# A change to a kernel

A Trainium2 kernel in raw Bass. Each change is traced through the code before it is run; then its result is given, and at the end why.

## The inputs

From the reference program:

~~~python
kernel_name = 'mk_recurrent_d4_jaxref_r8_984bf0'
~~~

The reference program's inputs, by name, type and shape:

~~~text
L0_attn_x: float32 [1, 2048, 128]
L0_attn_Wq: float32 [128, 128]
L0_attn_bq: float32 [128]
L0_attn_Wk: float32 [128, 128]
L0_attn_bk: float32 [128]
L0_attn_Wv: float32 [128, 128]
L0_attn_bv: float32 [128]
L0_attn_Wo: float32 [128, 128]
L0_attn_bo: float32 [128]
L0_ffn_weight: float32 [128, 128]
L0_ffn_aux_weight1: float32 [128, 128]
L0_ffn_aux_weight2: float32 [128, 128]
L0_ffn_bias: float32 [128]
L1_attn_Wq: float32 [128, 128]
L1_attn_bq: float32 [128]
L1_attn_Wk: float32 [128, 128]
L1_attn_bk: float32 [128]
L1_attn_Wv: float32 [128, 128]
L1_attn_bv: float32 [128]
L1_ffn_router_weight: float32 [32, 128]
L1_ffn_e_score_bias: float32 [32]
L1_ffn_gate_up_proj: float32 [32, 128, 128]
L1_ffn_down_proj: float32 [32, 128, 64]
L1_ffn_shared_gate_w: float32 [128, 128]
L1_ffn_shared_up_w: float32 [128, 128]
L1_ffn_shared_down_w: float32 [128, 128]
L2_attn_W_qkv: float32 [384, 128]
L2_attn_b_qkv: float32 [384]
L2_ffn_Wg: float32 [128, 24]
L2_ffn_W1: float32 [24, 128, 512]
L2_ffn_b1: float32 [24, 512]
L2_ffn_W2: float32 [24, 512, 128]
L2_ffn_b2: float32 [24, 128]
L2_ffn_ln_hid_w: float32 [4, 512]
L2_ffn_ln_hid_b: float32 [4, 512]
L2_ffn_ln_out_w: float32 [128]
L2_ffn_ln_out_b: float32 [128]
L3_attn_qw: float32 [128, 128]
L3_attn_kw: float32 [128, 128]
L3_attn_vw: float32 [128, 128]
L3_attn_ow: float32 [128, 128]
L3_ffn_Wr: float32 [128, 8]
L3_ffn_br: float32 [8]
L3_ffn_W1: float32 [8, 128, 512]
L3_ffn_b1: float32 [8, 512]
L3_ffn_W2: float32 [8, 512, 128]
L3_ffn_b2: float32 [8, 128]
~~~

## The kernel

This version passes the check below. Parts that the changes do not touch are left out, as marked.

~~~python
from contextlib import ExitStack
import concourse.bass as bass
import numpy as np
from concourse import mybir
F32, BF16, I32 = mybir.dt.float32, mybir.dt.bfloat16, mybir.dt.int32
ALU, ACT, AX = mybir.AluOpType, mybir.ActivationFunctionType, mybir.AxisListType
T = 2048
D = 128
P = 128
NT = T // P
BLK = 512
NB = T // BLK
TPB = BLK // P
HEADS = 16
HD = D // HEADS
PARTS = 3
STK = PARTS * PARTS * HD
VW = 32
# ... lines 19 to 28 left out
        self.engine, self.sem, self.n = engine, sem, 0
# ... lines 30 to 33 left out
class Stage:
# ... lines 35 to 43 left out
    def sb(self, name, shape, dt=F32):
        return self.ctx.enter_context(self.nc.sbuf_tensor(f"{self.tag}_{name}", list(shape), dt))
    def ps(self, name, shape, dt=F32):
        return self.ctx.enter_context(self.nc.psum_tensor(f"{self.tag}_{name}", list(shape), dt))
    def sem(self, name):
        sem = self.nc.alloc_semaphore(f"{self.tag}_{name}")
# ... lines 50 to 56 left out
    for _ in range(3):
# ... lines 58 to 84 left out
def norm(nc, K, layer, loads=()):
    with Stage(nc, f"norm{layer}") as S:
        stats, mv = K.stats, S.sb("mv", [P, NT, 2])
        var, rstd, tmp = S.sb("var", [P, NT]), S.sb("rstd", [P, NT]), S.sb("tmp", [P, NT])
        pT = S.ps("pT", [P, 2, BLK])
        order, normed, turned, kept = (S.sem(n) for n in ("order", "normed", "turned", "kept"))
        block = S.block()
        @block.sync
        def _(sp):
            for dst, src, sem in loads:
                sp.dma_start(dst, src).then_inc(sem, 16)
        @block.scalar
        def _(act):
            for c in range(NB):
                act.wait_ge(turned, c + 1)
                act.activation(K.xnT[:, c * BLK:(c + 1) * BLK], pT[:, c % 2, :], ACT.Copy).then_inc(kept, 1)
        @block.vector
        def _(dve):
            chain = Chain(dve, order)
            if layer == 0:
                for t in range(NT):
                    last = dve.bn_stats(stats[:, t, :], K.x[:, t, :])
                chain(last)
            for t in range(NT):
                last = dve.bn_aggr(mv[:, t, :], stats[:, t, :])
            chain(last)
            chain(dve.tensor_scalar(var[:, :], mv[:, :, 1], LN_EPS, None, ALU.add))
            rsqrt(dve, chain, rstd[:, :], var[:, :], tmp[:, :])
            for t in range(NT):
                dve.tensor_scalar(K.xn[:, t, :], K.x[:, t, :], mv[:, t, 0:1], rstd[:, t:t + 1],
                                  ALU.subtract, ALU.mult).then_inc(normed, 1)
        @block.tensor
        def _(pe):
            for t in range(NT):
                if t % TPB == 0 and t >= 2 * TPB:
                    pe.wait_ge(kept, t // TPB - 1)
                pe.wait_ge(normed, t + 1)
                mm = pe.transpose(pT[:, t // TPB % 2, t % TPB * P:(t % TPB + 1) * P], K.xn[:, t, :], K.ident[:, :])
                if t % TPB == TPB - 1:
                    mm.then_inc(turned, 1)
class Top1Routing:
    def __init__(self, nc, K, S, logits_bank, places_bank):
        E, SH = L3_E, [P, NT, L3_E]
        self.K = K
        self.raw, self.shifted, self.gates, self.hit, self.cand, self.chosen, self.base, self.count, self.through = (
            S.sb(n, SH) for n in ("raw", "shifted", "gates", "hit", "cand", "chosen", "base", "count", "through"))
        self.ones_of = S.sb("ones_of", SH, BF16)
        self.none, self.total, self.idx, self.slot = (S.sb(n, [P, NT]) for n in ("none", "total", "idx", "slot"))
        self.fills, self.tiles_of, self.end, self.start = (
            S.sb("fills", [P, E, NT]), S.sb("tiles_of", [P, E]), S.sb("end", [P, E]), S.sb("start", [P, E]))
        self.behind, self.expert = S.sb("behind", [P, L3_TILES, E]), S.sb("expert", [P, L3_TILES])
        self.routed, self.exp_ready, self.exped, self.order, self.picked, self.located, self.counted = (
            S.sem(f"route_{n}") for n in ("routed", "exp_ready", "exped", "order", "picked", "located", "counted"))
# ... lines 138 to 156 left out
    def dve_step(self, dve, i):
        K, E, SH = self.K, L3_E, [P, NT, L3_E]
# ... lines 159 to 186 left out
        if i == 3:
            dve.wait_ge(self.located, 1)
            chain(dve.tensor_copy(self.count[:, :, :], self.counts))
            for e in range(E):
                last = dve.tensor_tensor_scan(self.through[:, :, e], self.count[:, :, e], self.none[:, :], 0.0,
# ... lines 192 to 218 left out
def head_projections(nc, K, layer, wq, wk, wv, bq=None, bk=None, bv=None, rope=None, loads=()):
    with Stage(nc, f"proj{layer}") as S:
# ... lines 221 to 223 left out
        parts = [[S.sb(f"part{w}{a}", [P, T], BF16) for a in range(PARTS)] for w in range(2)]
# ... lines 225 to 230 left out
        (projected, vproj, taken, vkept, scaled_q, order, whole, hi, r1, mid, lo, stored) = (
            S.sem(n) for n in ("projected", "vproj", "taken", "vkept", "scaled_q", "order", "whole", "hi", "r1", "mid",
# ... lines 233 to 241 left out
        def _(sp):
            if rope:
                sp.wait_ge(K.rope_loaded, 32)
            for dst, src, sem in loads:
                sp.dma_start(dst, src).then_inc(sem, 16)
            for w in range(2):
                for a, done in enumerate((hi, mid, lo)):
                    sp.wait_ge(done, NB * (w + 1))
                    sp.dma_start(K.parts[w][:, a, :, :], parts[w][a][:, :]).then_inc(stored, 16)
            sp.wait_ge(stored, 16 * 2 * PARTS)
        @block.tensor
        def _(pe):
# ... lines 254 to 256 left out
            for n in range(N):
                w, b = divmod(n, NB)
                cols = slice(b * BLK, (b + 1) * BLK)
# ... lines 260 to 283 left out
        def _(act):
# ... lines 285 to 291 left out
            for n in range(N + 1):
                w, b = divmod(n, NB)
                cols = slice(b * BLK, (b + 1) * BLK)
                if n < N and not rope:
# ... lines 296 to 298 left out
                    act.activation(full[:, n % 4, :], pq[:, n % 4, :], ACT.Identity, bias=(bias[:, :], bk)[w],
                                   scale=scale if w == 0 else 1.0).then_inc(taken, 1)
                if n < N:
                    act.wait_ge(whole, n + 1)
                    act.activation(parts[w][0][:, cols], full[:, n % 4, :], ACT.Copy).then_inc(hi, 1)
# ... lines 304 to 310 left out
            if rope:
                for c in range(NB):
                    act.wait_ge(vproj, c + 1)
                    act.activation(*v_block(c), ACT.Copy).then_inc(vkept, 1)
        @block.vector
        def _(dve):
            chain = Chain(dve, order)
            dve.wait_ge(K.weights_loaded, WEIGHT_LOADS)
            if rope:
                dve.wait_ge(K.rope_loaded, 32)
            def turn(n):
                w, b = divmod(n, NB)
                cols = slice(b * BLK, (b + 1) * BLK)
                dve.wait_ge(projected, n + 1)
                chain(dve.tensor_tensor(swp[:, n % 2, :], ps_swap[:, n % 2, :], rope[3][:, cols], ALU.mult))
                if n >= 4:
                    dve.wait_ge(hi, n - 3)
                chain(dve.tensor_tensor(full[:, n % 4, :], pq[:, n % 4, :], rope[2][:, cols], ALU.mult))
                dve.tensor_tensor(full[:, n % 4, :], full[:, n % 4, :], swp[:, n % 2, :], ALU.add).then_inc(whole, 1)
            if rope:
                turn(0)
            for n in range(N + 1):
                if rope and n + 1 < N:
                    turn(n + 1)
                if n < N:
                    w, b = divmod(n, NB)
                    dve.wait_ge(hi, n + 1)
                    if n >= 4:
                        dve.wait_ge(lo, n - 3)
                    dve.tensor_tensor(rest[:, n % 4, :], full[:, n % 4, :], parts[w][0][:, b * BLK:(b + 1) * BLK],
                                      ALU.subtract).then_inc(r1, 1)
                if n >= 1:
                    w, b = divmod(n - 1, NB)
                    cols = slice(b * BLK, (b + 1) * BLK)
                    dve.wait_ge(mid, n)
                    dve.tensor_tensor(parts[w][2][:, cols], rest[:, (n - 1) % 4, :], parts[w][1][:, cols],
                                      ALU.subtract).then_inc(lo, 1)
                if rope:
                    for i, at in enumerate(ROUTE_AT):
                        if at == n:
                            routing.dve_step(dve, i)
            if not rope:
                for c in range(NB):
                    dve.wait_ge(vproj, c + 1)
                    dst, src = v_block(c)
                    dve.tensor_tensor(dst, src, bv.unsqueeze(1).broadcast_to([P, TPB, D]), ALU.add).then_inc(vkept, 1)
def causal_plan(causal):
# ... lines 358 to 405 stand in the diff
                               "used", "ot_kept", "zeroed"))
        v_preset = S.sem("v_preset")
        ones_set = [S.sem(f"ones_set{i}") for i in range(ROUND)]
# ... lines 409 to 415 stand in the diff
            with engine.Fori(start // ROUND, LOOPED // ROUND) as p:
                for c in range(ROUND):
                    one_head(p, c)
            for h in range(LOOPED, HEADS):
# ... lines 420 to 425 stand in the diff
                h = ROUND * p + c
                for r in range(PARTS):
                    rows = slice(r * PARTS * HD, (r + 1) * PARTS * HD)
                    sp.dma_start(qs[c % ROUND][rows, :], K.parts[0][h].rearrange("a d t -> (a d) t"))\
# ... lines 430 to 452 stand in the diff
        def _(pool):
            def take_v(p, c):
                h = ROUND * p + c
                if not isinstance(h, int) or h >= ROUND:
                    pool.wait_ge(ot_stored[c % ROUND], 16 * NB * (p + c // ROUND))
                pool.tensor_copy(vh[c % ROUND][:, :, 0:HD], K.v[:, :, bass.ds(h * HD, HD)]).then_inc(v_in, 1)
            def one_head(p, c):
                h = ROUND * p + c
                if exists(p, c + 1):
                    pool.wait_ge(used, NT * h + 2)
                    take_v(p, c + 1)
                pool.wait_ge(ot_kept, h + 2)
                for b in range(NB):
                    pool.dma_start(K.head_out[h, :, b * BLK:(b + 1) * BLK], ot[c][b * 32:b * 32 + HD + 1, :])\
                        .then_inc(ot_stored[c], 16)
            for i in range(1, ROUND):
                pool.memset(ks[i][64:96, :], 1.0).then_inc(ones_set[i], 1)
                pool.wait_ge(ones_set[i], 1)
            for i in range(ROUND):
                pool.memset(vh[i][:, :, HD:VW], 0.0).then_inc(zeroed, 1)
            pool.wait_ge(zeroed, ROUND)
            for i in range(ROUND):
                pool.memset(vh[i][:, :, HD:HD + 1], 1.0).then_inc(v_preset, 1)
            pool.wait_ge(v_preset, ROUND)
            take_v(0, 0)
            if scatter:
                scatter.start(pool)
            every_head(pool, one_head, start=ROUND)
            if scatter:
                scatter.finish(pool)
            for c in range(ROUND):
# ... lines 484 to 593 stand in the diff
                dve.wait_ge(splitting, 4 * g + 3)
                dve.tensor_copy(max_parts[:, 1, :], left[:, :]).then_inc(splitting, 1)
                dve.wait_ge(splitting, 4 * g + 4)
                dve.tensor_tensor(max_parts[:, 2, :], left[:, :], max_parts[:, 1, :], ALU.subtract).then_inc(split, 1)
            def one_head(p, c):
                h = ROUND * p + c
# ... lines 600 to 608 stand in the diff
            dve.memset(max_parts[:, PARTS:, :], 0.0)
# ... lines 610 to 619 stand in the diff
        sums, den = S.sb("sums", [P, T]), S.sb("den", [P, T])
        h1, h2 = S.sb("h1", [P, T]), S.sb("h2", [P, T])
        biased = S.sb("biased", [P, NB, TPB, D])
        pH, pR = S.ps("pH", [P, NB, BLK]), S.ps("pR", [P, NB, BLK])
        (loaded, inverted, scaled, ffn, ffn_kept, rows, b_kept, tanhed, gated, order) = (S.sem(n) for n in (
            "loaded", "inverted", "scaled", "ffn", "ffn_kept", "rows", "b_kept", "tanhed", "gated", "order"))
        block = S.block()
        tiles = [slice(c * TPB, (c + 1) * TPB) for c in range(NB)]
        @block.sync
        def _(sp):
            sp.dma_start(den[:, :], K.head_out[:, HD:HD + 1, :].broadcast_to([HEADS, HD, T])).then_inc(loaded, 16)
            sp.wait_ge(loaded, 16)
            sp.dma_start(sums[:, :], K.head_out[:, 0:HD, :]).then_inc(loaded, 16)
            sp.wait_ge(loaded, 32)
        @block.vector
        def _(dve):
            chain = Chain(dve, order)
            def row_of(name):
                return K.row[name][:, :].unsqueeze(1).broadcast_to([P, TPB, D])
            def rows_in(c):
                return pR[:, c, :].rearrange("p (t d) -> p t d", d=D)
            dve.wait_ge(loaded, 16)
            for c in range(NB):
                cols = slice(c * BLK, (c + 1) * BLK)
                dve.reciprocal(den[:, cols], den[:, cols]).then_inc(inverted, 1)
            for c in range(NB):
                dve.wait_ge(rows, c + 1)
                dve.tensor_tensor(biased[:, c], rows_in(c), row_of("L0_ffn_bias"), ALU.add).then_inc(b_kept, 1)
            for c in range(NB):
                cols = slice(c * BLK, (c + 1) * BLK)
                dve.wait_ge(inverted, c + 1)
                dve.wait_ge(loaded, 32)
                dve.tensor_tensor(sums[:, cols], sums[:, cols], den[:, cols], ALU.mult).then_inc(scaled, 1)
            for c in range(NB):
                dve.wait_ge(rows, NB + c + 1)
# ... lines 655 to 674 left out
        def _(pe):
            def to_rows(c, feature_major, w):
# ... lines 677 to 679 left out
                mm.then_inc(rows, 1)
# ... lines 681 to 696 left out
class Top6Routing:
    def __init__(self, nc, K, A, S):
        E = L1_E
        self.K, self.A = K, A
        self.shifted, self.gates, self.score, self.mask, self.hit = (
            S.sb(n, [P, NT, E]) for n in ("shifted", "gates", "score", "mask", "hit"))
        self.mx, self.total = S.sb("mx", [P, NT]), S.sb("total", [P, NT])
        self.top, self.place = S.sb("top", [P, NT, 8]), S.sb("place", [P, NT, 8])
        self.place_u = S.sb("place_u", [P, NT, 8], mybir.dt.uint32)
        self.parts = S.sb("parts", [P, NT, PARTS, E], BF16)
# ... lines 707 to 712 left out
    def make_selection(self, act):
        act.wait_ge(self.sel_in, 16)
        act.activation(self.K.sel[:, :], self.sel_f[:, :], ACT.Copy).then_inc(self.sel_made, 1)
# ... lines 716 to 720 left out
    def pe_turn(self, pe, banks):
        pe.wait_ge(self.split, 1)
# ... lines 723 to 727 left out
    def act_exp(self, act):
        act.wait_ge(self.exp_ready, 1)
        act.activation(self.gates[:, :, :], self.shifted[:, :, :], ACT.Exp).then_inc(self.exped, 1)
# ... lines 731 to 735 left out
    def dve_step(self, dve, i, bank):
        K, E = self.K, L1_E
        shape = [P, NT, E]
        gates, total, mask, hit, parts = self.gates[:, :, :], self.total[:, :], self.mask[:, :, :], self.hit[:, :, :], \
# ... lines 740 to 749 left out
        if i == 1:
            dve.wait_ge(self.exped, 1)
# ... lines 752 to 756 left out
        if i == 2:
            for t in range(NT):
                last = dve.max(self.top[:, t, :], self.score[:, t, :])
            chain(last)
        if i == 3:
            for t in range(NT):
                last = dve.max_index(self.place_u[:, t, :], self.top[:, t, :], self.score[:, t, :])
# ... lines 764 to 779 left out
        if i == 12:
# ... lines 781 to 783 left out
            dve.tensor_tensor(parts[:, :, 2, :], hit, parts[:, :, 1, :], ALU.subtract).then_inc(self.split, 1)
def attention_row_sums(nc, K, A, layer, wq, wk, wv, bq, bk, bv):
    scale = float(np.float32(1.0) / np.sqrt(np.float32(D)))
    with Stage(nc, f"rowsum{layer}") as S:
        qT, kT = S.sb("qT", [P, T]), S.sb("kT", [P, T])
        probs = S.sb("probs", [P, 2, T])
        row_max, neg, zero_neg = S.sb("row_max", [P, NT]), S.sb("neg", [P, NT]), S.sb("zero_neg", [P, NT])
        den, zero_p = K.row_den, K.row_zero
        pS = [S.ps(f"pS{n}", [P, T]) for n in range(2)]
        (projected, kept, vproj, vkept, scored, maxed, exped, order) = (
            S.sem(n) for n in ("projected", "kept", "vproj", "vkept", "scored", "maxed", "exped", "order"))
# ... lines 795 to 803 left out
        def _(pe):
# ... lines 805 to 817 left out
            for i in range(NT):
# ... lines 819 to 822 left out
                hi = (i + 1) * P
                for b in range(-(-hi // BLK)):
                    c0, c1 = b * BLK, min((b + 1) * BLK, hi)
                    diag = c1 == hi
# ... lines 827 to 835 left out
        def _(act):
# ... lines 837 to 841 left out
            for i in range(NT):
# ... lines 843 to 846 left out
                hi = (i + 1) * P
# ... lines 848 to 877 left out
class SingleHeadAttention:
    def __init__(self, nc, K, S, wq, wk, wv, bq, bk, bv):
        self.nc, self.K = nc, K
# ... lines 881 to 889 left out
        self.before = [sum(self.groups[:i]) for i in range(NT + 1)]
    def room(self, S):
        self.probs = [S.sb(f"probs{n}", [P, T]) for n in range(2)]
        self.probsT = S.sb("probsT", [P, 2, NT, P])
        self.pS, self.pT, self.pO = S.ps("pS", [P, NB, BLK]), S.ps("pT", [P, 2, BLK]), S.ps("pO", [P, BLK])
# ... lines 895 to 912 left out
    def pe_step(self, pe, i, lo, hi):
        K = self.K
        def scores(i):
            if i >= 1:
                pe.wait_ge(self.exped, i)
            end = (i + 1) * P
            for b in range(-(-end // BLK)):
                w = min(BLK, end - b * BLK)
                diag = b == i // TPB
# ... lines 922 to 926 left out
        def turn(i):
            pe.wait_ge(self.exped, i + 1)
            for c in range(self.groups[i]):
                n = self.before[i] + c
                if n >= 2:
                    pe.wait_ge(self.turn_kept, n - 1)
                for j in range(c * TPB, min(i + 1, (c + 1) * TPB)):
                    mm = pe.transpose(self.pT[:, n % 2, j % TPB * P:(j % TPB + 1) * P],
                                      self.probs[i % 2][:, j * P:(j + 1) * P], K.ident[:, :])
                mm.then_inc(self.turned, 1)
# ... lines 937 to 1096 left out
LOOP_EXPERTS = 4
# ... lines 1098 to 1100 left out
    lo, hi = tiles
# ... lines 1102 to 1109 left out
        weight, slot, held = S.sb("weight", [P, 2, NT]), S.sb("slot", [P, 2, NT]), S.sb("held", [P, 2, NT])
        place = S.sb("place", [P, 2, NT])
        attention.room(S)
        consts_in, routed, exp_ready, exped, order, picked, located, placed, combined, scattered = (
            S.sem(n) for n in ("consts_in", "routed", "exp_ready", "exped", "order", "picked", "located", "placed",
                               "combined", "scattered"))
# ... lines 1116 to 1212 left out
def expert_pass(nc, K, tag, src, weights, bias, width_in, width_out, dst, resident=None):
    F = width_in // P
    R = L2_HALF
    with Stage(nc, tag) as S:
        rows = [S.sb(f"rows{j}", [R, 2, width_in]) for j in range(LOOP_EXPERTS)]
# ... lines 1218 to 1223 left out
        rows_in, w_in, bias_in, stored = ([S.sem(f"{n}{j}") for j in range(LOOP_EXPERTS)]
                                          for n in ("rows_in", "w_in", "bias_in", "stored"))
# ... lines 1226 to 1261 left out
            def turn(l, first, k):
                n = LOOP_HALVES * l + k
                if k % 2 == 0:
                    pe.wait_ge(rows_in[k // 2], 16 * (l + 1))
                if not first or k >= 2:
                    pe.wait_ge(turn_kept, n - 1)
                for f in range(F):
                    mm = pe.transpose(pT[:, k % 2, f * R:(f + 1) * R], rows[k // 2][:, k % 2, f * P:(f + 1) * P],
                                      K.ident[0:R, 0:R])
                mm.then_inc(turned, 1)
# ... lines 1272 to 1316 left out
def combine_top2(nc, K, A, last, attention, tiles):
    W = D if last else L2_H
    G = 1 if last else L2_GROUPS
    src = K.y_slots if last else K.h_slots
    RING = 2 * TPB
    with Stage(nc, f"combine{int(last)}") as S:
# ... lines 1323 to 1329 left out
        loaded, weighed, taken, order, normed, rectified, gated = (S.sem(n) for n in (
# ... lines 1331 to 1333 left out
        lo, hi = tiles
        steps = list(range(lo, hi + 1))
        places = [steps[len(steps) * k // (2 * NB):len(steps) * (k + 1) // (2 * NB)] for k in range(2 * NB)]
# ... lines 1337 to 1373 left out
        def _(dve):
# ... lines 1375 to 1385 left out
            for c in range(NB):
# ... lines 1387 to 1398 left out
                for t in group:
                    dve.wait_ge(taken, t + 1)
                    end = dve.bn_stats(stats[:, t, :], mixed[:, t % RING, :])
# ... lines 1402 to 1404 left out
                for t in group:
                    end = dve.bn_aggr(mv[:, t, :], stats[:, t, :])
# ... lines 1407 to 1411 left out
                for t in group:
                    m = mixed[:, t % RING, :]
                    end = dve.scalar_tensor_tensor(m, m, mv[:, t, 0:1], ln_w[:, g, :], ALU.subtract, ALU.mult)
# ... lines 1415 to 1448 left out
def layer2(nc, K, A):
    with Stage(nc, "single") as S:
        attention = SingleHeadAttention(nc, K, S, K.w["L2_Wq"], K.w["L2_Wk"], K.w["L2_Wv"], K.col["L2_bq"],
                                        K.col["L2_bk"], K.row["L2_bv"])
        with Stage(nc, "first") as first:
            w1, w1_in = first.sb("w1", [D, L2_E, 1, L2_H]), first.sem("w1_in")
            loads = [(w1[:, e:e + LOOP_EXPERTS], A["L2_W1"][:, e:e + LOOP_EXPERTS], w1_in)
# ... lines 1456 to 1465 left out
class Top1Scatter:
    def __init__(self, nc, K):
        self.K, self.scattered = K, nc.alloc_semaphore("scattered3")
# ... lines 1469 to 1476 left out
def experts_top1(nc, K, out):
    LAST = L3_TILES - 1
    with Stage(nc, "experts3") as S:
        rows, rowsT = [S.sb(f"rows{n}", [P, D]) for n in range(2)], S.sb("rowsT", [P, 2, P])
# ... lines 1481 to 1490 left out
        rows_in, stored = ([S.sem(f"{n}{k}") for k in range(2)] for n in ("rows_in", "stored"))
# ... lines 1492 to 1496 left out
        pS = [pT[:, 0, :], pT[:, 1, :], pH[:, 0, :], pH[:, 1, :]]
# ... lines 1498 to 1512 left out
        def _(sp):
            def load(i, n):
# ... lines 1515 to 1539 left out
        def _(pe):
            def turn(i, n):
                if reused(i):
                    pe.wait_ge(turn_kept, 2 * i + n - 1)
                pe.wait_ge(rows_in[n], 16 * (i + 1))
                pe.transpose(pT[:, n, 0:P], rows[n][:, :], K.ident[:, :]).then_inc(turned, 1)
            def open_tile(i, n):
# ... lines 1547 to 1550 left out
                pe.matmul(pH[:, n, :], rowsT[:, n, :], K.w1_3[:, e, :], start=True, stop=True).then_inc(opened, 1)
# ... lines 1552 to 1575 left out
            pe.wait_ge(K.l3_loaded, L3_LOADS)
# ... lines 1577 to 1589 left out
        def _(act):
            def keep_turned(i, n):
# ... lines 1592 to 1594 left out
                act.activation(rowsT[:, n, :], pT[:, n, 0:P], ACT.Copy).then_inc(turn_kept, 1)
# ... lines 1596 to 1613 left out
        def _(dve):
            def add_bias(i, n):
# ... lines 1616 to 1619 left out
                dve.tensor_tensor(inner[:, n, :], pH[:, n, :], K.b1_3[:, e, :], ALU.add).then_inc(biased, 1)
            def body(i, n):
# ... lines 1622 to 1627 left out
                dve.tensor_tensor(outs[:, n, :], pY[:, n, 0:D], K.b2_3[:, e, :], ALU.add).then_inc(kept, 1)
            dve.wait_ge(K.l3_loaded, L3_LOADS)
# ... lines 1630 to 1633 left out
            for b in range(NB):
                cols = slice(b * BLK, (b + 1) * BLK)
                dve.reciprocal(den[:, cols], den[:, cols]).then_inc(inverted, 1)
                dve.wait_ge(inverted, b + 1)
                dve.tensor_tensor(sums[:, cols], sums[:, cols], den[:, cols], ALU.mult).then_inc(scaled, 1)
# ... lines 1639 to 1655 left out
def recurrent_layers(nc, A, out):
    with ExitStack() as ctx:
        def sb(name, shape, dt=F32):
            return ctx.enter_context(nc.sbuf_tensor(f"k_{name}", list(shape), dt))
        def dram(name, shape, dt=F32):
            return nc.dram_tensor(f"k_{name}_dram", tuple(shape), dt, kind="Internal").ap()
        K = Kept()
        K.x, K.xn, K.s, K.g, K.v = (sb(n, [P, NT, D]) for n in ("x", "xn", "s", "g", "v"))
        K.xnT = sb("xnT", [D, T])
        K.ident = sb("ident", [P, P])
        K.ident_b, K.above_b, K.ones_b, K.neg_above, K.neg_below = (
            sb(n, [P, P], BF16) for n in ("ident_b", "above_b", "ones_b", "neg_above", "neg_below"))
        K.squares = sb("squares", [D, len(SQUARES), D])
        K.w = {n: K.squares[:, i, :] for i, n in enumerate(SQUARES)}
        K.narrow = sb("narrow", [P, sum(NARROW.values())])
        K.col, at = {}, 0
        for n, width in NARROW.items():
            K.col[n] = K.narrow[:, at:at + width]
            at += width
        K.iota, K.floor, K.after = K.col["c_iota"], K.col["c_floor"], K.col["c_after"]
        K.wr1, K.wg2, K.wr3 = K.col["wr1"], K.col["wg2"], K.col["wr3"]
        K.sgate1, K.sup1, K.sdown1 = K.w["sgate1"], K.w["sup1"], K.w["sdown1"]
        K.rows_of = sb("rows_of", [P, sum(ROWS.values())])
        K.row, at = {}, 0
        for n, width in ROWS.items():
            K.row[n] = K.rows_of[:, at:at + width]
            at += width
        K.stats = sb("stats", [P, NT, 6])
        K.coef = sb("coef", [P, 2, NT])
        K.slot_i, K.place_i = sb("slot_i", [P, 2, NT], I32), sb("place_i", [P, 2, NT], I32)
        K.parts = [dram(f"parts{w}", (HEADS, PARTS, HD, T), BF16) for w in range(2)]
        K.head_out = dram("head_out", (HEADS, HD + 1, T))
        slots_x, slots_hid = (dram(n, ((L2_SLOTS + 2 * T) * w,)) for n, w in (("x_slots", D), ("hid_slots", L2_H)))
        K.x_slots, K.hid_slots = (a.rearrange("(n d) -> n d", d=w) for a, w in ((slots_x, D), (slots_hid, L2_H)))
        K.h_slots, K.y_slots = dram("h_slots", (L2_SLOTS, L2_H)), dram("y_slots", (L2_SLOTS, D))
        slots_x3 = dram("x3_slots", (L3_TILES * P * D,))
        K.x3_slots, K.y3_slots = slots_x3.rearrange("(n d) -> n d", d=D), dram("y3_slots", (L3_TILES * P, D))
        K.to_clear = [a[0:n * w].rearrange("(p c) -> p c", p=P) for a, n, w in (
            (slots_x, L2_SLOTS, D), (slots_hid, L2_SLOTS, L2_H), (slots_x3, L3_TILES * P, D))]
        K.slot3_i, K.gate = sb("slot3_i", [P, NT], I32), sb("gate", [P, NT])
        K.tile_expert = sb("tile_expert", [P, L3_TILES], I32)
        K.weights_loaded, K.l1_loaded, K.rope_loaded, K.l3_loaded, K.cleared = (
            nc.alloc_semaphore(n) for n in ("weights_loaded", "l1_loaded", "rope_loaded", "l3_loaded", "cleared"))
        K.clears = 16 * sum(-(-a.shape[1] // CLEAR) for a in K.to_clear)
        with ExitStack() as layer1:
            def sb1(name, shape, dt=F32):
                return layer1.enter_context(nc.sbuf_tensor(f"k_{name}", list(shape), dt))
            K.zeros = sb1("zeros", [P, CLEAR])
            K.combT, K.sel = sb1("combT", [PARTS * L1_E, T], BF16), sb1("sel", [PARTS * L1_E, L1_J * P], BF16)
# ... lines 1705 to 1709 left out
            norm(nc, K, 0)
            head_projections(nc, K, 0, K.w["L0_attn_Wq"], K.w["L0_attn_Wk"], K.w["L0_attn_Wv"], K.col["L0_attn_bq"],
                             K.col["L0_attn_bk"], K.row["L0_attn_bv"])
            attention_heads(nc, K, 0, causal=False)
            finish_layer0(nc, K)
            loads = [(dst[:], A[n], K.l1_loaded) for dst, n in ((K.gate1, "gate1"), (K.up1, "up1"), (K.down1, "down1"))]
            loads += [(a[:, c:min(c + CLEAR, a.shape[1])], K.zeros[:, 0:min(CLEAR, a.shape[1] - c)], K.cleared)
                      for a in K.to_clear for c in range(0, a.shape[1], CLEAR)]
            norm(nc, K, 1, loads)
            attention_row_sums(nc, K, A, 1, K.w["L1_attn_Wq"], K.w["L1_attn_Wk"], K.w["L1_attn_Wv"], K.col["L1_attn_bq"],
                               K.col["L1_attn_bk"], K.row["L1_attn_bv"])
# ... lines 1721 to 1735 stand in the diff
    i, tok = np.arange(P), np.arange(NT)[None, :] * P + np.arange(P)[:, None]
    masks = np.stack([i[None, :] > i[:, None], i[None, :] < i[:, None], np.ones((P, P), bool)], axis=1)
    c = {"c_ident": np.eye(P), "c_masks": masks, "c_iota": np.broadcast_to(np.arange(L1_E), (P, L1_E)),
         "c_floor": np.where(tok == T - 1, LOWEST, 0.0), "c_after": T - 1 - tok}
    sel1 = np.zeros((PARTS, L1_E, L1_E, L1_I))
    sel1[:, np.arange(L1_E), np.arange(L1_E)] = 1
    c["c_sel1"] = sel1.reshape(PARTS * L1_E, L1_E * L1_I)
    group = np.arange(NT) // (NT // L2_GROUPS)
    c["c_base2"] = np.broadcast_to(2 * L2_HALF * np.arange(L2_E) + L2_CAP * group[:, None], (P, NT, L2_E))
    c["c_spare2"] = L2_SLOTS + T * np.arange(2)[None, :, None] + tok[:, None, :]
    f32 = np.float32
    freq = np.arange(T, dtype=f32)[None, :] * (f32(1) / f32(10000) ** (np.arange(0, HD, 2, dtype=f32) / f32(HD)))[:, None]
    sign = np.where(np.arange(HD) % 2 == 0, -1, 1)[:, None]
    c["c_cos"] = np.tile(np.repeat(np.cos(freq), 2, axis=0), (HEADS, 1))
    c["c_sin"] = np.tile(np.repeat(np.sin(freq), 2, axis=0) * sign, (HEADS, 1))
    c = {n: np.ascontiguousarray(a, dtype=np.float32) for n, a in c.items()}
    return c
def layouts(I):
    A = {n: a for n, a in I.items() if n[:3] in ("L0_", "L1_", "L3_") or n.startswith("L2_ffn")}
    A["x"] = A.pop("L0_attn_x").reshape(T, D)
    gate_up = A.pop("L1_ffn_gate_up_proj")
    A["gate1"] = gate_up[:, :L1_I].reshape(L1_E * L1_I, D).T
    A["up1"] = gate_up[:, L1_I:].reshape(L1_E * L1_I, D).T
    A["down1"] = A.pop("L1_ffn_down_proj").transpose(0, 2, 1).reshape(L1_J, P, D).transpose(1, 0, 2)
    for n, m in (("sgate1", "shared_gate_w"), ("sup1", "shared_up_w"), ("sdown1", "shared_down_w"),
                 ("wr1", "router_weight")):
        A[n] = A.pop("L1_ffn_" + m).T
    for n, m in enumerate("qkv"):
        A["L2_W" + m] = I["L2_attn_W_qkv"][n * D:(n + 1) * D].T
# ... lines 1765 to 1778 left out
def kernel(**inputs):
# ... lines 1780 to 1782 left out
    arrays, A = {}, {}
    laid_out = layouts({n: np.asarray(a) for n, a in inputs.items()})
    for name, a in laid_out.items():
        a = np.ascontiguousarray(a)
        arrays[f"in_{name}_dram"] = a
        A[name] = nc.dram_tensor(f"in_{name}_dram", a.shape, mybir.dt.from_np(a.dtype), kind="ExternalInput").ap()
# ... lines 1789 to 1792 left out
~~~

## The check

Each version is built for the chip and then run in the instruction-level simulator with its race detector on. The run must end, and the outputs must be finite and agree with the reference within bounds. A version can fail by a data race, a semaphore race, a deadlock, NaN or inf, wrong values, a read of memory that it has not written, or a refusal by the build. The simulator fills memory that was never written with NaN and refuses most reads of bytes that still belong to an earlier tile.

## Change 1, to the kernel above

~~~diff
--- before.py
+++ after.py
@@ -358,48 +358,48 @@
     units, runs = [], []
     for u in range(NT):
         lo = u * P if causal else 0
-        halves = []
-        for a in range(2):
-            cols = [(b, max(b * BLK, lo), (b + 1) * BLK) for b in (2 * a, 2 * a + 1) if (b + 1) * BLK > lo]
-            if cols:
-                halves.append((a, cols))
-        units.append(halves)
+        units.append([(b, max(b * BLK, lo), (b + 1) * BLK) for b in range(NB) if (b + 1) * BLK > lo])
     for i in range(NT):
         hi = (i + 1) * P if causal else T
-        runs += [(i, b, min(BLK, hi - b * BLK), causal and hi <= (b + 1) * BLK) for b in range(NB) if b * BLK < hi]
+        blocks = [(b, min(BLK, hi - b * BLK)) for b in range(NB) if b * BLK < hi]
+        for k in range(0, len(blocks), 2):
+            runs.append((i, blocks[k:k + 2], causal and k + 2 >= len(blocks)))
     return units, runs
 def attention_heads(nc, K, layer, causal, scatter=None):
     units, runs = causal_plan(causal)
-    NR = len(runs)
-    chunks = [(u, a, cols) for u, halves in enumerate(units) for a, cols in halves]
+    ITEMS = len(runs)
+    chunks = [(u, cols) for u, blocks in enumerate(units) for cols in blocks]
     NC = len(chunks)
     first_chunk = [min(n for n, c in enumerate(chunks) if c[0] == u) for u in range(NT)] + [NC]
     ROUND = 3
     LOOPED = (HEADS - 2) // ROUND * ROUND
-    TURN_AT = 12 if causal else 3
-    ITEMS = NR + 1
-    LEAD = TURN_AT + ITEMS // (3 if causal else 4)
+    SLACK = 2
+    LEAD = SLACK + ITEMS // (3 if causal else 4)
     EVEN = 550
-    FILLED = 3
-    load = [EVEN + sum(c1 - c0 for _, cols in units[u] for _, c0, c1 in cols) for u in range(NT)]
+    FILLED, RING = 2, 3
+    HALF = 64
+    load = [EVEN + sum(c1 - c0 for _, c0, c1 in blocks) for blocks in units]
     upto = [round(ITEMS * sum(load[:u]) / sum(load)) for u in range(NT + 1)]
-    items = list(range(TURN_AT)) + [None] + list(range(TURN_AT, NR))
-    first_items = [None] + list(range(NR))
+    TURN_UNIT = min(u for u in range(NT) if upto[u] + LEAD >= ITEMS + SLACK)
+    TURN_AT = first_chunk[TURN_UNIT + 1]
+    EVENTS = NC + 1
     def ahead(u):
         return [(1, j) if j < ITEMS else (2, j - ITEMS) for j in range(upto[u] + LEAD, upto[u + 1] + LEAD)]
     with Stage(nc, f"heads{layer}") as S:
         qs = [S.sb(f"qs{i}", [P, T], BF16) for i in range(ROUND)]
         ks = [S.sb(f"ks{i}", [P, T], BF16) for i in range(ROUND)]
+        qd = [S.sb(f"qd{i}", [P, T], BF16) for i in range(ROUND)]
+        kd = [S.sb(f"kd{i}", [P, T], BF16) for i in range(ROUND)]
         vh = [S.sb(f"vh{i}", [P, NT, VW]) for i in range(ROUND)]
         ot = [S.sb(f"ot{i}", [P, BLK]) for i in range(ROUND)]
         probs = [S.sb(f"probs{i}", [P, T]) for i in range(2)]
-        run_max = S.sb("run_max", [P, NT, NB])
+        run_max = S.sb("run_max", [P, NT, NB // 2])
         neg_max = S.sb("neg_max", [P, NT])
         left, warm = S.sb("left", [P, NT]), S.sb("warm", [P, 1])
         max_parts = S.sb("max_parts", [P, P // NT, NT], BF16)
         max_rows = S.sb("max_rows", [PARTS * NT, P], BF16)
-        pS = S.ps("pS", [P, 2, 2 * BLK])
-        pM = S.ps("pM", [P, FILLED, BLK])
+        pS = S.ps("pS", [P, RING, BLK])
+        pM = S.ps("pM", [P, FILLED, 2 * BLK])
         pO = S.ps("pO", [P, BLK])
         preset, scored, exped, filled, taken, splitting, split, rows_in, v_in, used, ot_kept, zeroed = (
             S.sem(n) for n in ("preset", "scored", "exped", "filled", "taken", "splitting", "split", "rows_in", "v_in",
@@ -409,7 +409,7 @@
         stacked = [S.sem(f"stacked{i}") for i in range(ROUND)]
         ot_stored = [S.sem(f"ot_stored{i}") for i in range(ROUND)]
         block = S.block()
-        LOADS = 6
+        LOADS = 12
         def every_head(engine, one_head, start=0):
             for h in range(start):
                 one_head(h // ROUND, h % ROUND)
@@ -420,6 +420,8 @@
                 one_head(h // ROUND, h % ROUND)
         def exists(p, c):
             return not isinstance(p, int) or ROUND * p + c < HEADS
+        def place(p, c, n):
+            return n + (1 if n >= TURN_AT and exists(p, c + 1) else 0)
         @block.sync
         def _(sp):
             def load_stacks(p, c):
@@ -430,23 +432,29 @@
                       .then_inc(stacked[c % ROUND], 16)
                     sp.dma_start(ks[c % ROUND][rows, :], K.parts[1][h, r].unsqueeze(0).broadcast_to([PARTS, HD, T]))\
                       .then_inc(stacked[c % ROUND], 16)
-            def load_max_rows(p, c):
-                g = ROUND * p + c
-                last = not exists(p, c + 1)
-                sp.wait_ge(taken, ITEMS * (g + 1) + (0 if last else TURN_AT))
+                for r in range(PARTS):
+                    n = PARTS if r < PARTS - 1 else PARTS - 1
+                    rows = slice(HALF + r * PARTS * HD, HALF + (r * PARTS + n) * HD)
+                    sp.dma_start(qd[c % ROUND][rows, :], K.parts[0][h, 0:n].rearrange("a d t -> (a d) t"))\
+                      .then_inc(stacked[c % ROUND], 16)
+                    sp.dma_start(kd[c % ROUND][rows, :], K.parts[1][h, r].unsqueeze(0).broadcast_to([n, HD, T]))\
+                      .then_inc(stacked[c % ROUND], 16)
+            def load_max_rows(c):
                 for a in range(PARTS):
                     sp.dma_start(qs[c % ROUND][STK + a:STK + a + 1, :].rearrange("o (t c) -> o t c", c=P),
                                  max_rows[a * NT:(a + 1) * NT, :]).then_inc(rows_in, 16)
             def one_head(p, c):
                 if exists(p, c + 2):
-                    sp.wait_ge(scored, NC * (ROUND * p + c) + 1)
+                    sp.wait_ge(scored, EVENTS * (ROUND * p + c) + 2)
                     load_stacks(p, c + 2)
                 if exists(p, c + 1):
-                    load_max_rows(p, c + 1)
+                    sp.wait_ge(exped, EVENTS * (ROUND * p + c) + TURN_AT + 2)
+                    load_max_rows(c + 1)
             for c in range(2):
                 sp.wait_ge(ones_set[c], 1)
                 load_stacks(0, c)
-            load_max_rows(0, 0)
+            sp.wait_ge(exped, 1)
+            load_max_rows(0)
             sp.wait_ge(ones_set[2], 1)
             every_head(sp, one_head)
         @block.gpsimd
@@ -484,110 +492,124 @@
                 pool.wait_ge(ot_stored[c], 16 * NB * len(range(c, HEADS, ROUND)))
         @block.tensor
         def _(pe):
-            def fill(p, c, j, run):
-                g, n = ROUND * p + c, ITEMS * (ROUND * p + c) + j - 1
-                slot = (ITEMS * c + j - 1) % FILLED
+            def fill(p, c, j):
+                n, slot = ITEMS * (ROUND * p + c) + j, j % FILLED
+                i, blocks, masked = runs[j]
+                if j == 0:
+                    pe.wait_ge(stacked[c % ROUND], 16 * LOADS * (p + c // ROUND + 1))
                 if not isinstance(n, int) or n >= FILLED:
                     pe.wait_ge(taken, n - FILLED + 1)
-                if run is None:
-                    pe.wait_ge(split, g)
-                    pe.transpose(pM[:, slot, :].bitcast(BF16)[:, 0:P],
-                                 max_parts[:, :, :].rearrange("p a t -> p (a t)"), K.ident_b[:, :]).then_inc(filled, 1)
-                else:
-                    i, b, w, masked = runs[run]
-                    if run == 0:
-                        pe.wait_ge(stacked[c % ROUND], 16 * LOADS * (p + c // ROUND + 1))
-                    mm = pe.matmul(pM[:, slot, 0:w], qs[c % ROUND][0:STK, i * P:(i + 1) * P],
-                                   ks[c % ROUND][0:STK, b * BLK:b * BLK + w], start=True, stop=not masked)
-                    if masked:
-                        mm = pe.matmul(pM[:, slot, w - P:w], K.ident_b[:, :], K.neg_above[:, :], start=False, stop=True)
+                for k, (b, w) in enumerate(blocks):
+                    rows = slice(k * HALF, (k + 1) * HALF)
+                    last = k == len(blocks) - 1
+                    mm = pe.matmul(pM[:, slot, k * BLK:k * BLK + w], (qs, qd)[k][c % ROUND][rows, i * P:(i + 1) * P],
+                                   (ks, kd)[k][c % ROUND][rows, b * BLK:b * BLK + w], start=True,
+                                   stop=not (masked and last))
+                if not masked:
                     mm.then_inc(filled, 1)
+            def mask(j):
+                _, blocks, masked = runs[j]
+                if masked:
+                    end = (len(blocks) - 1) * BLK + blocks[-1][1]
+                    pe.matmul(pM[:, j % FILLED, end - P:end], K.ident_b[:, :], K.neg_above[:, :], start=False,
+                              stop=True).then_inc(filled, 1)
+            def fill_all(p, todo):
+                k = 0
+                while k < len(todo):
+                    n = 1 if runs[todo[k][1]][2] and k + 1 < len(todo) and not runs[todo[k + 1][1]][2] else FILLED
+                    for c, j in todo[k:k + n]:
+                        fill(p, c, j)
+                    for c, j in todo[k:k + n]:
+                        mask(j)
+                    k += n
+            def turn(p, c, event):
+                e, slot = event
+                if not isinstance(e, int) or e >= RING:
+                    pe.wait_ge(exped, e - RING + 1)
+                pe.wait_ge(split, ROUND * p + c + 1)
+                pe.transpose(pS[:, slot, :].bitcast(BF16)[:, 0:P], max_parts[:, :, :].rearrange("p a t -> p (a t)"),
+                             K.ident_b[:, :]).then_inc(scored, 1)
             def score_chunk(p, c, n):
                 h = ROUND * p + c
-                u, _, cols = chunks[n]
+                u, (b, c0, c1) = chunks[n]
+                e = EVENTS * h + place(p, c, n) + 1
+                slot = (EVENTS * c + place(p, c, n) + 1) % RING
                 if n == 0:
                     pe.wait_ge(rows_in, 16 * PARTS * (h + 1))
-                if not isinstance(h, int) or h > 0 or n >= 2:
-                    pe.wait_ge(exped, NC * h + n - 1)
-                for b, c0, c1 in cols:
-                    o = c0 % (2 * BLK)
-                    diag = causal and c0 == u * P
-                    mm = pe.matmul(pS[:, (NC * c + n) % 2, o:o + c1 - c0],
-                                   ks[c % ROUND][0:STK + PARTS, u * P:(u + 1) * P],
-                                   qs[c % ROUND][0:STK + PARTS, c0:c1], start=True, stop=not diag)
-                    if diag:
-                        mm = pe.matmul(pS[:, (NC * c + n) % 2, o:o + P], K.ident_b[:, :], K.neg_below[:, :],
-                                       start=False, stop=True)
+                if not isinstance(e, int) or e >= RING:
+                    pe.wait_ge(exped, e - RING + 1)
+                diag = causal and c0 == u * P
+                mm = pe.matmul(pS[:, slot, 0:c1 - c0], ks[c % ROUND][0:STK + PARTS, u * P:(u + 1) * P],
+                               qs[c % ROUND][0:STK + PARTS, c0:c1], start=True, stop=not diag)
+                if diag:
+                    mm = pe.matmul(pS[:, slot, 0:P], K.ident_b[:, :], K.neg_below[:, :], start=False, stop=True)
                 mm.then_inc(scored, 1)
             def sum_unit(p, c, u):
                 h = ROUND * p + c
                 if u == 0:
                     pe.wait_ge(v_in, h + 1)
                     pe.wait_ge(ot_kept, h + 1)
-                pe.wait_ge(exped, NC * h + first_chunk[u + 1])
-                for _, cols in units[u]:
-                    for b, c0, c1 in cols:
-                        mm = pe.matmul(pO[b * 32:b * 32 + VW, c0 - b * BLK:c1 - b * BLK], vh[c][:, u, :],
-                                       probs[u % 2][:, c0:c1], start=(u == 0),
-                                       stop=(u == (4 * b + 3 if causal else NT - 1)))
+                pe.wait_ge(exped, EVENTS * h + place(p, c, first_chunk[u + 1] - 1) + 2)
+                for b, c0, c1 in units[u]:
+                    mm = pe.matmul(pO[b * 32:b * 32 + VW, c0 - b * BLK:c1 - b * BLK], vh[c][:, u, :],
+                                   probs[u % 2][:, c0:c1], start=(u == 0),
+                                   stop=(u == (4 * b + 3 if causal else NT - 1)))
                 mm.then_inc(used, 1)
             def one_head(p, c):
                 for u in range(NT):
-                    todo = [(c + d, j, items[j]) for d, j in ahead(u) if exists(p, c + d)]
-                    if not exists(p, c + 2):
-                        todo += [(c + d, 0, None) for d, j in ahead(u)
-                                 if not exists(p, c + d) and exists(p, c + d - 1) and j == TURN_AT]
+                    fill_all(p, [(c + d, j) for d, j in ahead(u) if exists(p, c + d)])
+                    if u == TURN_UNIT and exists(p, c + 1):
+                        turn(p, c + 1, (EVENTS * (ROUND * p + c) + TURN_AT + 1, (EVENTS * c + TURN_AT + 1) % RING))
                     if u < NT - 1:
-                        scores = [(c, n) for n in range(first_chunk[u + 1], first_chunk[u + 2])]
-                    else:
-                        scores = [(c + 1, n) for n in range(first_chunk[1])] if exists(p, c + 1) else []
-                    places = len(scores) + 2
-                    for k in range(places):
-                        for item in todo[len(todo) * k // places:len(todo) * (k + 1) // places]:
-                            fill(p, *item)
-                        if k < len(scores):
-                            score_chunk(p, *scores[k])
-                        elif k == len(scores):
-                            sum_unit(p, c, u)
+                        for n in range(first_chunk[u + 1], first_chunk[u + 2]):
+                            score_chunk(p, c, n)
+                    elif exists(p, c + 1):
+                        for n in range(first_chunk[1]):
+                            score_chunk(p, c + 1, n)
+                    sum_unit(p, c, u)
             pe.wait_ge(preset, 1)
-            for j in range(1, ITEMS):
-                fill(0, 0, j, first_items[j])
-            for j, run in enumerate(items[:LEAD]):
-                fill(0, 1, j, run)
+            fill_all(0, [(0, j) for j in range(ITEMS)] + [(1, j) for j in range(SLACK)])
+            turn(0, 0, (0, 0))
+            fill_all(0, [(1, j) for j in range(SLACK, LEAD)])
             for n in range(first_chunk[1]):
                 score_chunk(0, 0, n)
             every_head(pe, one_head)
         @block.scalar
         def _(act):
+            def keep_rows(event):
+                e, slot = event
+                act.wait_ge(scored, e + 1)
+                act.activation(max_rows[:, :], pS[:, slot, :].bitcast(BF16)[0:PARTS * NT, 0:P], ACT.Copy)\
+                   .then_inc(exped, 1)
             def one_head(p, c):
                 h = ROUND * p + c
-                for n, (u, _, cols) in enumerate(chunks):
-                    act.wait_ge(scored, NC * h + n + 1)
-                    act.wait_ge(used, NT * h + u + 1)
-                    c0, c1 = cols[0][1], cols[-1][2]
-                    o = c0 % (2 * BLK)
-                    act.activation(probs[u % 2][:, c0:c1], pS[:, (NC * c + n) % 2, o:o + c1 - c0], ACT.Exp)\
-                       .then_inc(exped, 1)
+                for n, (u, (b, c0, c1)) in enumerate(chunks):
+                    if n == TURN_AT and exists(p, c + 1):
+                        keep_rows((EVENTS * h + TURN_AT + 1, (EVENTS * c + TURN_AT + 1) % RING))
+                    slot = (EVENTS * c + place(p, c, n) + 1) % RING
+                    act.wait_ge(scored, EVENTS * h + place(p, c, n) + 2)
+                    if n == first_chunk[u]:
+                        act.wait_ge(used, NT * h + u + 1)
+                    act.activation(probs[u % 2][:, c0:c1], pS[:, slot, 0:c1 - c0], ACT.Exp).then_inc(exped, 1)
             act.activation(warm[:, :], K.x[:, 0, 0:1], ACT.Exp)
+            keep_rows((0, 0))
             every_head(act, one_head)
         @block.vector
         def _(dve):
-            def take(p, c, j, run):
-                g, n = ROUND * p + c, ITEMS * (ROUND * p + c) + j - 1
-                slot = (ITEMS * c + j - 1) % FILLED
+            def take(p, c, j):
+                g, n = ROUND * p + c, ITEMS * (ROUND * p + c) + j
+                i, blocks, _ = runs[j]
                 dve.wait_ge(filled, n + 1)
-                if run is not None:
-                    i, b, w, _ = runs[run]
-                    dve.reduce_max(run_max[:, i, b:b + 1], pM[:, slot, 0:w], AX.X).then_inc(taken, 1)
-                else:
-                    if not isinstance(g, int) or g > 1:
-                        dve.wait_ge(rows_in, 16 * PARTS * (g - 1))
-                    dve.tensor_copy(max_rows[:, :], pM[:, slot, :].bitcast(BF16)[0:PARTS * NT, 0:P]).then_inc(taken, 1)
-                if j < ITEMS - 1 or not exists(p, c):
+                width = sum(w for _, w in blocks)
+                k = blocks[0][0] // 2
+                dve.reduce_max(run_max[:, i, k:k + 1], pM[:, j % FILLED, 0:width], AX.X).then_inc(taken, 1)
+                if j < ITEMS - 1:
                     return
-                dve.wait_ge(taken, ITEMS * (g + 1) - 1)
+                dve.wait_ge(taken, ITEMS * (g + 1))
                 dve.tensor_reduce(neg_max[:, :], run_max[:, :, :], AX.X, ALU.max, negate=True).then_inc(splitting, 1)
                 dve.wait_ge(splitting, 4 * g + 1)
+                if not isinstance(g, int) or g > 0:
+                    dve.wait_ge(rows_in, 16 * PARTS * g)
                 dve.tensor_copy(max_parts[:, 0, :], neg_max[:, :]).then_inc(splitting, 1)
                 dve.wait_ge(splitting, 4 * g + 2)
                 dve.tensor_tensor(left[:, :], neg_max[:, :], max_parts[:, 0, :], ALU.subtract).then_inc(splitting, 1)
@@ -600,9 +622,7 @@
                 for u in range(NT):
                     for d, j in ahead(u):
                         if exists(p, c + d):
-                            take(p, c + d, j, items[j])
-                        elif exists(p, c + d - 1) and j == TURN_AT:
-                            take(p, c + d, 0, None)
+                            take(p, c + d, j)
                 dve.wait_ge(used, NT * (h + 1) + 2)
                 dve.tensor_copy(ot[c][:, :], pO[:, :]).then_inc(ot_kept, 1)
             dve.memset(ks[0][64:96, :], 1.0).then_inc(ones_set[0], 1)
@@ -610,10 +630,10 @@
             dve.memset(run_max[:, :, :], LOWEST).then_inc(preset, 1)
             dve.engine_nop().then_inc(used, 2)
             dve.engine_nop().then_inc(ot_kept, 1)
-            for j in range(1, ITEMS):
-                take(0, 0, j, first_items[j])
-            for j, run in enumerate(items[:LEAD]):
-                take(0, 1, j, run)
+            for j in range(ITEMS):
+                take(0, 0, j)
+            for j in range(LEAD):
+                take(0, 1, j)
             every_head(dve, one_head)
 def finish_layer0(nc, K):
     with Stage(nc, "finish0") as S:
@@ -1721,15 +1741,17 @@
             ffn_top6(nc, K)
         norm(nc, K, 2)
         layer2(nc, K, A)
-        K.cos, K.sin = sb("cos", [D, T]), sb("sin", [D, T])
         K.w1_3, K.w2_3 = sb("w1_3", [D, L3_E, L3_H]), sb("w2_3", [P, L3_E, L3_F, D])
         K.b1_3, K.b2_3 = sb("b1_3", [P, L3_E, L3_H]), sb("b2_3", [P, L3_E, D])
-        norm(nc, K, 3, [(K.cos[:], A["c_cos"], K.rope_loaded), (K.sin[:], A["c_sin"], K.rope_loaded)])
-        head_projections(nc, K, 3, K.w["L3_attn_qw"], K.w["L3_attn_kw"], K.w["L3_attn_vw"],
-                         rope=(K.w["L3_qw_swapped"], K.w["L3_kw_swapped"], K.cos, K.sin),
-                         loads=[(dst[:], src, K.l3_loaded) for dst, src in (
-                             (K.w1_3, A["w1_3"]), (K.w2_3, A["w2_3"]), (K.b1_3, A["L3_ffn_b1"].partition_broadcast(P)),
-                             (K.b2_3, A["L3_ffn_b2"].partition_broadcast(P)))])
+        with ExitStack() as rotary:
+            K.cos, K.sin = (rotary.enter_context(nc.sbuf_tensor(f"k_{n}", [D, T], F32)) for n in ("cos", "sin"))
+            norm(nc, K, 3, [(K.cos[:], A["c_cos"], K.rope_loaded), (K.sin[:], A["c_sin"], K.rope_loaded)])
+            head_projections(nc, K, 3, K.w["L3_attn_qw"], K.w["L3_attn_kw"], K.w["L3_attn_vw"],
+                             rope=(K.w["L3_qw_swapped"], K.w["L3_kw_swapped"], K.cos, K.sin),
+                             loads=[(dst[:], src, K.l3_loaded) for dst, src in (
+                                 (K.w1_3, A["w1_3"]), (K.w2_3, A["w2_3"]),
+                                 (K.b1_3, A["L3_ffn_b1"].partition_broadcast(P)),
+                                 (K.b2_3, A["L3_ffn_b2"].partition_broadcast(P)))])
         attention_heads(nc, K, 3, causal=True, scatter=Top1Scatter(nc, K))
         experts_top1(nc, K, out)
 def constants():
~~~

### Trace

1. Hunks in order.
 - `causal_plan`: `units[u]` becomes one list of 512-column blocks. `runs` pair up key blocks.
 - Constants: `ITEMS`, `SLACK`, `LEAD`, `TURN_UNIT`, `TURN_AT`, `EVENTS`, `RING=3`, `FILLED=2`, `HALF=64`.
 - Buffers: new `qd`, `kd` (six `[P, T]` bf16); `run_max` has 2 columns; `pS` is 3×1 bank and `pM` 2×2 banks.
 - `LOADS` 12; `place` added.
 - sync: loads of `qd`/`kd`; waits on `exped` before `load_max_rows`.
 - PE: `fill`, `mask`, `fill_all`, `turn`, `score_chunk`, `sum_unit`.
 - ACT: `keep_rows` takes over the copy to `max_rows`.
 - DVE: `take` loses that copy and gains a `rows_in` wait.
 - Layer 3: `K.cos`, `K.sin` live in the `rotary` stack, closed before attention.

2. Constants, causal. Block counts per `i` are 1,2,3,4 (four each), so pairs give 8·1+8·2 = 24 items. Chunks are 4·(4+3+2+1) = 40, `EVENTS`=41. `load[u]`=2598−128u, sum 26208, and `upto` = 0,2,5,7,9,11,13,14,16,17,19,20,21,22,23,23,24. `LEAD`=2+8=10. `TURN_UNIT` is the first u with upto+10≥26: u=8. `TURN_AT`=first_chunk[9]=16+12+2=30. Non-causal: 32 items, 64 chunks, `EVENTS`=65, upto=2u, `LEAD`=10, `TURN_UNIT`=12, `TURN_AT`=52.

3. PSUM. Old: 4+3+1 banks. New: `pS` 3, `pM` 4, `pO` 1 = 8 banks of 2 KiB. It fits exactly. Each matmul output stays in one bank, since the offset is `k * BLK` with w≤512.

4. Loads of the new stacks. r=0 rows 64:88, r=1 rows 88:112, r=2 with n=2 rows `64+48 : 64+64` = 112:128. All of 64:128 in `qd` and `kd` is written. Per r four DMAs, so 12 = `LOADS`. Contents are the eight products that rows 0:64 of `qs`/`ks` hold; only low×low is missing, and only from the maximum used as softmax shift. The exact scores still use rows 0:75, and the same shift enters numerator and denominator, so values hold.

5. Does `fill` read anything unwritten or still being loaded? Item 0 waits `stacked` at `16 * LOADS * (p + c // ROUND + 1)`: 192 for heads 0–2, 384 for 3–5. All twelve DMAs are needed to reach it, and no later batch on that semaphore starts before the PE passed it. Closed. Operands start at partitions 0 or 64 on both sides, legal row positions.

6. Ring of `pM`. Item n waits `taken` ≥ n−1, so item n−2 is gone. Slot `j % 2` continues across heads because 24 and 32 are even. First head: n=0,1 no wait; n=2 needs 1; head 1 j=1 needs 24, item 23 taken. The `filled` order under grouping: [unmasked, masked] increments a then b; [masked, masked] goes fill, fill, mask, mask, increments in order; [masked, unmasked] is cut to n=1. So `filled` ≥ n+1 names item n. Does filling b before mask a block? b waits only for the item before a. Closed.

7. Mask position: i=5, blocks (0,512),(1,256), end=768, columns 640:768, block 1 offset 128:256, the diagonal. i=8, second pair is the single block (2,128): end=128, columns 0:128. `start=False` after the item's own `start=True` on the same columns adds; the other item's start lies in another bank. PSUM rules on the Trainium skill's PSUM page put clearing at bank × quadrant, so a partner's `start=True` clears nothing here. Row tiles of 64 at 0 and 64 write different banks; the mask uses all rows and so shares rows with its predecessor. Matmuls complete in program order by the TensorE page, so the increment on the k=1 matmul also covers k=0.

8. `take`: width 1024 spans two contiguous banks of one slot, both fully written; reading several banks in one instruction is stated in the Trainium skill's advanced details. `run_max` column `blocks[0][0] // 2` is 0 or 1; column 1 for i<8 stays at `LOWEST` from the memset. `tensor_reduce` waits `taken` ≥ ITEMS·(g+1), all items of g. The next head's maxima follow the `splitting` wait on that reduce.

9. Event counts. Event 0 is head 0's turn. Chunk n of head h is event 41h+place+1: chunk 29 at 30, turn 31, chunk 30 at 32, chunk 39 at 41, next head's chunk 0 at 42. No gaps. ACT waits `place + 2` and `e + 1`, both the event's count. PE order: at u=7 chunks 28, 29; at u=8 turn then 30, 31. ACT does `keep_rows` just before n=30. They agree. The last head has no turn and `place`=n. Slots: 41·3p is a multiple of 3, and `c+1=3` gives the slot of c=0.

10. Deadlock at the ring? The PE scores unit u+1 before `sum_unit(u)`. With four chunks the last waits for the first one's exp, which needs `used` ≥ 16h+u+2 for unit u+1. With 2 from the nop and u units summed, `used` is 16h+u+2. Exactly enough. At head change, chunk 3 of h+1 waits for chunk 0's exp, needing 16h+17, reached after unit 14. The turn adds one event but the last chunk still waits three back. Closed.

11. Deadlock at `turn`? For head h+1, item 23 is filled at u=6 and (2,0),(2,1) at u=7, (2,2) at u=8; DVE takes 23, splits, then continues. Its wait `rows_in` ≥ 48g with g=h+1 needs heads 0..h, loaded earlier. Prologue: turn 0 needs split 1, g=0 has no such wait. `ahead` covers (1,10..23),(2,0..9), meeting the prologue's LEAD of 10.

12. `max_parts` reuse: DVE's `rows_in` wait implies the previous transpose, ACT copy and DMA are done. `max_rows` reuse: split → transpose → `scored` → ACT carries that same wait. `rows_in` at 48g cannot be filled by head g's DMAs, because these follow split g+1. Closed for race and semaphore race alike.

13. sync: `scored` ≥ 41h+2 is chunk 0 of h done, so head h−1's score reads and all its fills are complete before stack (h+2)%3 is overwritten. `exped` ≥ 41h+32 is the turn copied; rows 72:75 of that `qs` were last read by head h−2. Stack h+2 is loaded before that wait, so u=7 fills do not starve.

14. `sum_unit` waits: u=8 uses chunk 29, 41h+31; u=15 gives 41h+42, matching event 41h+41. `start`/`stop` are unchanged.

15. `rotary`: cos and sin are read by `turn` in the projection stage only; the long-running `l3_loaded` DMAs target `w1_3` and its kin, outside the stack. What the stage's exit does between stages is left out. Space: the new buffers are 24 KiB per partition in layer 0, and 24−16 = 8 KiB net in layer 3; `SQUARES`, `L3_E`, `CLEAR` and others are not printed, so the total cannot be formed.

16. Transpose output is bf16 in `pS[:, slot, :].bitcast(BF16)[:, 0:P]`, even runs in one bank; ACT reads bf16 from PSUM at an aligned start, legal. Nothing printed breaks. The riskiest access is ACT's overwrite of `max_rows`, closed by `dve.wait_ge(rows_in, 16 * PARTS * g)`; the remaining doubt is SBUF space in layer 0 or 3. The forecast is a pass.

Verdict before the run: it passes the check (chance of passing: 84 in 100).

### Result

The version passed the check. It also gave the right result on a Trainium2 chip.

## Why change 1 passed

A near version failed with a data race:

~~~text
PsumBankConflict: PSUM bank conflict (core 0): DVE READ(heads3_pM) and the earlier PE WRITE(heads3_pM) both use PSUM bank 5, partitions 0-31, and nothing orders them: the earlier instruction is PE instruction #4772 and engine DVE is only synchronized with PE instructions through #4771.
Prior Instruction I-11887 :  PE Matmult out=[dt.float32@heads3_pM_set+1408:[[2048, 128], [1, 128]]] in=[dt.bfloat16@k_neg_above_set:[[128, 128], [1, 128]], dt.bfloat16@k_ident_b_set:[[128, 128], [1, 128]]] start_tensor_calc=False stop_tensor_calc=True tile_size=(128, 128) tile_position=(0, 0)  update:S[heads3_filled]++1
[cut]
~~~

From that version to this one:

~~~diff
--- before.py
+++ after.py
@@ -515,9 +515,12 @@
                               stop=True).then_inc(filled, 1)
             def fill_all(p, todo):
-                for k in range(0, len(todo), FILLED):
-                    for c, j in todo[k:k + FILLED]:
+                k = 0
+                while k < len(todo):
+                    n = 1 if runs[todo[k][1]][2] and k + 1 < len(todo) and not runs[todo[k + 1][1]][2] else FILLED
+                    for c, j in todo[k:k + n]:
                         fill(p, c, j)
-                    for c, j in todo[k:k + FILLED]:
+                    for c, j in todo[k:k + n]:
                         mask(j)
+                    k += n
             def turn(p, c, event):
                 e, slot = event
~~~

The weak point is `filled`: it carries no item name, only a count. `take` treats `dve.wait_ge(filled, n + 1)` as "item n is complete". A masked item increments only in `mask(j)`; an unmasked one increments inside `fill`.

The near version always grouped `FILLED` = 2 items. For a masked item followed by an unmasked one, the second item's increment comes first. DVE then passes the wait for the first item while its mask matmul is still unordered.

The message shows that matmul: output `heads3_pM_set+1408`, operands `k_neg_above` and `k_ident_b`, updating `heads3_filled`. 1408 = 1024 + 384, so slot 1, columns 384:512. The likely item is j=15 (i=11, single block 2), grouped with unmasked j=16 at u=2, where `ahead` yields 15 and 16. DVE is synchronized only through #4771 and the mask is #4772, so the count was met one instruction early.

The passing code sets `n = 1` for exactly that pairing, so mask 15 increments before fill 16. Other groupings increment in item order. The deciding rule, that a counted wait names an item only if increments come in item order, comes from the code. The Trainium skill's PSUM page adds that two engines on one bank and quadrant must be kept apart. The near version on a chip: not run.

The trace in hindsight. The forecast was right. Step 6 decided it: it checked the `filled` order for each grouping with a masked item and found `[masked, unmasked] is cut to n=1`, the line the near version lacks. Recounted: 24 items, 40 chunks, `EVENTS` 41, `LEAD` 10, `TURN_UNIT` 8, `TURN_AT` 30, and 52 without the mask. Step 15 rested on left-out sizes for SBUF space and on the unseen stage exit; the passing build settles the space. Step 7's remark that the mask shares array rows with its predecessor was not tested against a rule, though the chip run gave the right result.

To carry over. When some items signal in a later pass than others but share one counting semaphore, list every adjacent pairing within a group and check that increments still come in item order, since the consumer's count names the item only then.
